# A change to a kernel

A Trainium2 kernel in Tile for eight cores. Each change is traced through the code before it is run; then its result is given, and at the end why.

## The inputs

From the reference program:

~~~python
kernel_name = 'mk_seq_postln_d1_jaxref_r8_814f01'
~~~

The reference program's inputs, by name, type and shape, before any split over the cores:

~~~text
L0_attn_x: bfloat16 [16, 512, 128]
L0_attn_Wq: bfloat16 [128, 1024]
L0_attn_Wk: bfloat16 [128, 1024]
L0_attn_Wv: bfloat16 [128, 1024]
L0_attn_Wg: bfloat16 [128, 1024]
L0_attn_Wo: bfloat16 [1024, 128]
L0_ffn_lin0_w: bfloat16 [128, 128]
L0_ffn_lin0_b: bfloat16 [128]
L0_ffn_swi1_w1: bfloat16 [128, 128]
L0_ffn_swi1_b1: bfloat16 [128]
L0_ffn_swi1_w2: bfloat16 [128, 128]
L0_ffn_swi1_b2: bfloat16 [128]
L0_ffn_gate_w: bfloat16 [8, 128]
L0_ffn_exp_w1: bfloat16 [8, 128, 128]
L0_ffn_exp_w3: bfloat16 [8, 128, 128]
L0_ffn_exp_w2: bfloat16 [8, 128, 128]
L0_ffn_sh_w1: bfloat16 [128, 256]
L0_ffn_sh_w3: bfloat16 [128, 256]
L0_ffn_sh_w2: bfloat16 [256, 128]
L0_ffn_lin1_w: bfloat16 [128, 128]
L0_ffn_lin1_b: bfloat16 [128]
L0_ffn_swi2_w1: bfloat16 [128, 128]
L0_ffn_swi2_b1: bfloat16 [128]
L0_ffn_swi2_w2: bfloat16 [128, 128]
L0_ffn_swi2_b2: bfloat16 [128]
~~~

## The kernel

This version passes the check below.

~~~python
import numpy as np
import ml_dtypes
import concourse.bass as bass
from concourse import mybir
BF = mybir.dt.bfloat16
FH = mybir.dt.float16
F32 = mybir.dt.float32
U16 = mybir.dt.uint16
ALU = mybir.AluOpType
AF = mybir.ActivationFunctionType
T = 512
D = 128
H = 8
G = 4
NC = 4
NE = 8
CORES = ("core_a", "core_b", "hbm")
LOW = (1, 2, 4, 8, 16)
def input_shard_spec():
    return {"L0_attn_x": (CORES, None, None)}
def _tables():
    p = np.arange(128)
    ident = np.eye(128, dtype=np.float32)
    place = np.zeros((128, 4, 128), np.float32)
    for j in range(4):
        place[32 * j:32 * j + 32, j, 32 * j:32 * j + 32] = np.eye(32)
    diag = np.tile(np.eye(32, dtype=np.float32), (4, 1))
    bf = np.concatenate([ident, place.reshape(128, 512), diag], axis=1).astype(ml_dtypes.bfloat16)
    masks = np.zeros((128, len(LOW), 16), np.uint16)
    s = p % 32
    for li, h in enumerate(LOW):
        for j in range(16):
            blk = j // h
            masks[:, li, j] = (s // (2 * h) == blk) & (s % (2 * h) < h)
    return bf, masks.reshape(128, -1)
def kernel(tc, ins, outs):
    nc = tc.nc
    out = outs[0]
    V, S, P, Y = nc.vector, nc.scalar, nc.gpsimd, nc.sync
    MM = nc.tensor.matmul
    tab_bf, tab_m = _tables()
    d_bf = nc.inline_tensor(tab_bf, name="tab_bf")
    d_m = nc.inline_tensor(tab_m, name="tab_m")
    from contextlib import ExitStack
    with ExitStack() as es:
        es.enter_context(tc.block(name="body", schedule_with_timeline_sim=True))
        cp = es.enter_context(tc.sbuf_pool(name="const", bufs=1))
        wp = es.enter_context(tc.sbuf_pool(name="work", bufs=2))
        pp = es.enter_context(tc.psum_pool(name="ps", bufs=2))
        xt = cp.tile([128, 2, NC, D], BF, name="xt")
        xin = ins["L0_attn_x"]
        def load_x(s):
            Y.dma_start(out=xt[:, s], in_=xin[s].rearrange("(c p) d -> p c d", p=128))
        load_x(0)
        tb = cp.tile([128, 128 + 512 + 32], BF, name="tb")
        S.dma_start(out=tb[:], in_=d_bf[:, :])
        mk = cp.tile([128, len(LOW), 16], U16, name="mk")
        ident = tb[:, 0:128]
        place = tb[:, 128:640].rearrange("p (j m) -> p j m", j=4)
        dmask = tb[:, 640:672]
        def load(name, eng, shape=None, pat=None, **kw):
            ap = ins[name]
            if pat:
                src = ap.rearrange(pat, **kw)
            else:
                src = ap[tuple(slice(None) for _ in ap.shape)]
            t = cp.tile(list(src.shape), BF, name="w_" + name)
            eng.dma_start(out=t[:], in_=src)
            return t
        wk = load("L0_attn_Wk", Y)
        wq = load("L0_attn_Wq", S)
        wg = load("L0_attn_Wg", Y)
        S.dma_start(out=mk[:].rearrange("p l j -> p (l j)"), in_=d_m[:, :])
        load_x(1)
        wv = load("L0_attn_Wv", Y)
        wo = load("L0_attn_Wo", S, pat="(h v) d -> v h d", v=128)
        lin0 = load("L0_ffn_lin0_w", Y)
        s1w1 = load("L0_ffn_swi1_w1", Y)
        s1w2 = load("L0_ffn_swi1_w2", Y)
        gw = load("L0_ffn_gate_w", Y)
        ew1 = load("L0_ffn_exp_w1", Y, pat="e d h -> d e h")
        ew3 = load("L0_ffn_exp_w3", Y, pat="e d h -> d e h")
        ew2 = load("L0_ffn_exp_w2", Y, pat="e h d -> h e d")
        shw1 = load("L0_ffn_sh_w1", Y)
        shw3 = load("L0_ffn_sh_w3", Y)
        shw2 = load("L0_ffn_sh_w2", Y, pat="(a h) d -> h a d", h=128)
        lin1 = load("L0_ffn_lin1_w", Y)
        s2w1 = load("L0_ffn_swi2_w1", Y)
        s2w2 = load("L0_ffn_swi2_w2", Y)
        bcol = cp.tile([128, 4], BF, name="bcol")
        for i, n in enumerate(("lin0_b", "swi1_b1", "swi1_b2", "lin1_b")):
            Y.dma_start(out=bcol[:, i:i + 1], in_=ins["L0_ffn_" + n].rearrange("(p o) -> p o", o=1))
        brow = cp.tile([1, 2, D], BF, name="brow")
        for i, n in enumerate(("swi2_b1", "swi2_b2")):
            Y.dma_start(out=brow[:, i, :], in_=ins["L0_ffn_" + n].rearrange("(o d) -> o d", o=1))
        ones = cp.tile([128, 128], BF, name="ones")
        V.memset(ones[:], 1.0)
        mhalf = cp.tile([128, 32], F32, name="mhalf")
        V.memset(mhalf[:], -0.5)
        bcf = cp.tile([128, 4], F32, name="bcf")
        S.activation(bcf[:, 0:1], mhalf[:, 0:1], AF.Sigmoid)
        xT = cp.tile([128, 2, T], BF, name="xT")
        def transpose_x(s):
            tp = pp.tile([128, T], BF, name="tp", tag="low", bufs=2)
            for c in range(NC):
                nc.tensor.transpose(tp[:, c * 128:(c + 1) * 128], xt[:, s, c, :], ident)
            V.tensor_copy(xT[:, s, :], tp[:])
        transpose_x(0)
        wvo = cp.tile([128, H, D], BF, name="wvo")
        def make_wvo():
            wvT = cp.tile([128, H, D], BF, name="wvT")
            for hh in range(2):
                tp = pp.tile([128, T], BF, name="tp", tag="low", bufs=2)
                for j in range(4):
                    h = hh * 4 + j
                    nc.tensor.transpose(tp[:, j * 128:(j + 1) * 128], wv[:, h * 128:(h + 1) * 128], ident)
                V.tensor_copy(wvT[:, hh * 4:hh * 4 + 4, :].rearrange("p h d -> p (h d)"), tp[:])
            for hh in range(2):
                ps = pp.tile([128, 4, D], F32, name="wvops", tag="A", bufs=2)
                for j in range(4):
                    MM(ps[:, j, :], wvT[:, hh * 4 + j, :], wo[:, hh * 4 + j, :], start=True, stop=True)
                V.tensor_copy(wvo[:, hh * 4:hh * 4 + 4, :], ps[:])
        def project(s, gr, st, first):
            q = wp.tile([128, T, G], BF, name="q", bufs=4)
            k = wp.tile([128, T, G], BF, name="k", bufs=4)
            al = wp.tile([128, T, G], FH, name="al", bufs=4)
            sqk = wp.tile([128, T, G], BF, name="sqk", bufs=3)
            sqq = wp.tile([128, T, G], BF, name="sqq", bufs=3)
            st.update(q=q, k=k, al=al, sqk=sqk, sqq=sqq)
            n = 0
            todo = [(k, wk, AF.Copy), (q, wq, AF.Copy), (al, wg, AF.Sigmoid)]
            if not first:
                todo = todo[2:] + [todo[1], todo[0]]
            for dst, w, f in todo:
                for j in range(G):
                    tag = "A" if first and n % 2 else "proj"
                    n += 1
                    ps = pp.tile([128, T], F32, name="proj", tag=tag, bufs=2)
                    h = gr * G + j
                    MM(ps[:], w[:, h * 128:(h + 1) * 128], xT[:, s, :], start=True, stop=True)
                    if first and dst is k:
                        V.tensor_copy(dst[:, :, j], ps[:])
                    else:
                        S.activation(dst[:, :, j], ps[:], f)
                        if not first and dst is not al:
                            S.activation((sqk if dst is k else sqq)[:, :, j], ps[:], AF.Square)
                    if j % 2:
                        yield
                if dst is q and not first:
                    norms(st, "q")
        def unit_q(st):
            q, rb = st["q"], wp.tile([128, NC, G], BF, name="rb")
            V.tensor_copy(rb[:], st["rq"][:])
            for j in range(G):
                ps = pp.tile([128, T], F32, name="rqb", tag="proj", bufs=2)
                for c in range(NC):
                    MM(ps[:, c * 128:(c + 1) * 128], rb[:, c, j:j + 1].to_broadcast([128, 128]), ident, start=True, stop=True)
                V.tensor_tensor(q[:, :, j], q[:, :, j], ps[:], ALU.mult)
        def norms(st, x):
            sq = st["sq" + x]
            ps = pp.tile([128, NC, G], F32, name="ssps", tag="low", bufs=2)
            for c in range(NC):
                for g in range(G):
                    MM(ps[:, c, g:g + 1], sq[:, c * 128:(c + 1) * 128, g], ones[:, 0:1], start=True, stop=True)
            ss = wp.tile([128, NC, G], F32, name="ss" + x)
            V.tensor_scalar(ss[:], ps[:], 1e-24, None, ALU.max)
            r = wp.tile([128, NC, G], F32, name="r" + x, bufs=4)
            P.tensor_tensor(r[:].rearrange("p c g -> p (c g)"), ss[:].rearrange("p c g -> p (c g)"), mhalf[:, 0:NC * G], ALU.pow)
            st["r" + x] = r
        def obank(name, c, tags=("o", "proj")):
            tag = tags[c % 2]
            return pp.tile([128, G, D], F32, name=name, tag=tag, bufs=1 if tag == "o" else 2)
        def values(s, gr, st):
            v = wp.tile([128, NC, G, D], BF, name="v")
            st["v"] = v
            r = st["rk"]
            for c in range(NC):
                ps = obank("vps", c, ("o", "proj") if st["first"] else ("A", "A"))
                MM(ps[:], xT[:, s, c * 128:(c + 1) * 128], wvo[:, gr * G:(gr + 1) * G, :], start=True, stop=True)
                V.tensor_tensor(v[:, c], ps[:], r[:, c, :].unsqueeze(2).to_broadcast([128, G, D]), ALU.mult)
                yield
        OFF = {(0, 1): 0, (2, 3): 1, (0, 2): 2, (0, 3): 3, (1, 2): 4, (1, 3): 5}
        def attend(st):
            q, k, al = st["q"], st["k"], st["al"]
            Q = wp.tile([128, T, G], BF, name="Q")
            pw = {1: al}
            for h in (2, 4, 8, 16, 32, 64, 128):
                pw[h] = wp.tile([128, T // h, G], FH, name="P%d" % h)
            ad = wp.tile([128, G, NC, 32], BF, name="ad")
            A = wp.tile([128, G, NC, 128], BF, name="A")
            off = wp.tile([128, G, 6, 128], BF, name="off")
            st.update(A=A, off=off)
            if not st["first"]:
                unit_q(st)
            V.tensor_tensor(Q[:], q[:], al[:], ALU.mult)
            for h in (1, 2, 4, 8, 16, 32, 64):
                Pe = pw[h][:].rearrange("p (n two) g -> p n two g", two=2)
                P.tensor_tensor(pw[2 * h][:], Pe[:, :, 0, :], Pe[:, :, 1, :], ALU.mult)
            ps = pp.tile([128, G, NC, 32], F32, name="low0", tag="low", bufs=2)
            for g in range(G):
                for c in range(NC):
                    for j in range(4):
                        t0 = c * 128 + 32 * j
                        MM(ps[32 * j:32 * j + 32, g, c, :], k[:, t0:t0 + 32, g], q[:, t0:t0 + 32, g], start=True, stop=True,
                           tile_position=(0, 32 * j))
            V.tensor_tensor(ad[:].rearrange("p g c j -> p (g c) j"), ps[:].rearrange("p g c j -> p (g c) j"),
                            dmask.unsqueeze(1).to_broadcast([128, G * NC, 32]), ALU.mult)
            yield
            def up(h):
                Pe = pw[h][:].rearrange("p (n two) g -> p n two g", two=2)
                n = T // (2 * h)
                Qv = Q[:].rearrange("p (n two h) g -> p n two h g", two=2, h=h)
                Kv = k[:].rearrange("p (n two h) g -> p n two h g", two=2, h=h)
                q0 = {64: 1, 128: 1}.get(h, 0)
                k1 = {64: 3, 128: 1}.get(h, n)
                if h == 1:
                    V.tensor_tensor(Qv[:, :, 1, 0, :], Qv[:, :, 1, 0, :], Pe[:, :, 0, :], ALU.mult)
                    V.tensor_tensor(Kv[:, :, 0, 0, :], Kv[:, :, 0, 0, :], Pe[:, :, 1, :], ALU.mult)
                else:
                    V.tensor_tensor(Qv[:, q0:, 1, :, :], Qv[:, q0:, 1, :, :],
                                    Pe[:, q0:, 0, :].unsqueeze(2).to_broadcast([128, n - q0, h, G]), ALU.mult)
                    V.tensor_tensor(Kv[:, :k1, 0, :, :], Kv[:, :k1, 0, :, :],
                                    Pe[:, :k1, 1, :].unsqueeze(2).to_broadcast([128, k1, h, G]), ALU.mult)
            if st["first"]:
                P.tensor_tensor(st["sqq"][:], q[:], q[:], ALU.mult)
            for li, h in enumerate(LOW):
                ps = pp.tile([128, G, NC, 16], F32, name="low", tag="low", bufs=2)
                for g in range(G):
                    for c in range(NC):
                        for j in range(4):
                            t0 = c * 128 + 32 * j
                            rhs = Q[:, t0:t0 + 32, g].rearrange("p (n two h) -> p n two h", two=2, h=h)[:, :, 1, :]
                            MM(ps[32 * j:32 * j + 32, g, c, :], k[:, t0:t0 + 32, g], rhs, start=True, stop=True,
                               tile_position=(0, 32 * j))
                n = 16 // h
                adv = ad[:].rearrange("p g c (n two h) -> p (g c) n two h", two=2, h=h)[:, :, :, 1, :]
                V.copy_predicated(
                    adv,
                    mk[:, li, :].rearrange("p (n h) -> p n h", h=h).unsqueeze(1).to_broadcast([128, G * NC, n, h]),
                    ps[:].rearrange("p g c (n h) -> p (g c) n h", h=h))
                up(h)
                if h == 2:
                    norms(st, "k")
                if h == 8 and st["first"]:
                    norms(st, "q")
                yield
            if not st["first"]:
                yield from values(st["s"], st["gr"], st)
            res = st.get("res")
            dg = []
            for g in range(G):
                ps = pp.tile([128, NC, 128], F32, name="Aps", tag="A", bufs=2)
                for j in range(4):
                    MM(ps[:, :, 32 * j:32 * j + 32], place[:, j, :], ad[:, g], start=(j == 0), stop=True, skip_group_check=True)
                dg.append(ps)
                for c in range(NC):
                    for b in (0, 64):
                        t0 = c * 128 + b
                        MM(ps[b:b + 32, c, b + 32:b + 64], k[:, t0:t0 + 32, g], Q[:, t0 + 32:t0 + 64, g], start=False, stop=True,
                           tile_position=(0, b), skip_group_check=True)
                S.activation(A[:, g], ps[:], AF.Copy)
            up(32)
            yield
            for g2 in range(2):
                ps = pp.tile([128, 2, NC, 64], F32, name="A64", tag="A", bufs=2)
                for gg in range(2):
                    g = g2 * 2 + gg
                    for c in range(NC):
                        t0 = c * 128
                        MM(ps[0:64, gg, c, :], k[:, t0:t0 + 64, g], Q[:, t0 + 64:t0 + 128, g], start=True, stop=True)
                S.activation(A[0:64, 2 * g2:2 * g2 + 2, :, 64:128], ps[0:64], AF.Copy)
            up(64)
            yield
            v = st.get("v")
            def acc(c, lhsT, i):
                MM(res[:, c, :], lhsT, v[:, i, g, :], start=False, stop=True, skip_group_check=True)
            if res is not None:
                for c in range(NC):
                    for g in range(G):
                        acc(c, A[:, g, c, :], c)
            for g2 in range(2):
                ps = pp.tile([128, 2, 2, 128], F32, name="o128", tag="A", bufs=2)
                for gg in range(2):
                    g = g2 * 2 + gg
                    for b in range(2):
                        t0 = b * 256
                        MM(ps[:, gg, b, :], k[:, t0:t0 + 128, g], Q[:, t0 + 128:t0 + 256, g], start=True, stop=True)
                S.activation(off[:, 2 * g2:2 * g2 + 2, 0:2, :], ps[:], AF.Copy)
            up(128)
            yield
            if res is not None:
                for c in (1, 3):
                    for g in range(G):
                        acc(c, off[:, g, OFF[(c - 1, c)], :], c - 1)
            for g in range(G):
                ps = pp.tile([128, 2, 256], F32, name="o256", tag="A", bufs=2)
                for b in range(2):
                    MM(ps[:, b, :], k[:, b * 128:(b + 1) * 128, g], Q[:, 256:512, g], start=True, stop=True)
                S.activation(off[:, g, 2:6, :].rearrange("p b t -> p (b t)"), ps[:].rearrange("p b t -> p (b t)"), AF.Copy)
            yield
            if res is not None:
                for c in (2, 3):
                    for g in range(G):
                        for i in range(2):
                            acc(c, off[:, g, OFF[(i, c)], :], i)
                yield
        def outputs(st, res, c0, c1, tags):
            A, off, v, r = st["A"], st["off"], st["v"], st["rq"]
            for c in range(c0, c1):
                ps = obank("ops", c, tags)
                for g in range(G):
                    for i in range(c + 1):
                        lhsT = A[:, g, c, :] if i == c else off[:, g, OFF[(i, c)], :]
                        MM(ps[:, g, :], lhsT, v[:, i, g, :], start=(i == 0), stop=(i == c))
                ob = wp.tile([128, G, D], BF, name="ob", bufs=5)
                V.tensor_tensor(ob[:], ps[:], r[:, c, :].unsqueeze(2).to_broadcast([128, G, D]), ALU.mult)
                for g in range(G):
                    MM(res[:, c, :], ident, ob[:, g, :], start=False, stop=True, skip_group_check=True)
                yield
        def layernorm(src, dst, n, on_act):
            st = wp.tile([128, NC, 6], F32, name="st", bufs=3)
            mv = wp.tile([128, NC, 2], F32, name="mv", bufs=3)
            for c in range(n):
                V.bn_stats(st[:, c, :], src[:, c, :])
            for c in range(n):
                V.bn_aggr(mv[:, c, :], st[:, c, :])
            ve = wp.tile([128, NC], F32, name="ve", bufs=3)
            V.tensor_scalar(ve[:, 0:n], mv[:, 0:n, 1], 1e-5, None, ALU.add)
            rs = wp.tile([128, NC], F32, name="rs", bufs=3)
            P.tensor_tensor(rs[:, 0:n], ve[:, 0:n], mhalf[:, 0:n], ALU.pow)
            if on_act:
                nm = wp.tile([128, NC], F32, name="nm", bufs=3)
                V.scalar_tensor_tensor(nm[:, 0:n], mv[:, 0:n, 0], -1.0, rs[:, 0:n], ALU.mult, ALU.mult)
            for c in range(n):
                if on_act:
                    S.activation(dst[:, c, :], src[:, c, :], AF.Identity, bias=nm[:, c:c + 1], scale=rs[:, c:c + 1])
                else:
                    V.tensor_scalar(dst[:, c, :], src[:, c, :], mv[:, c, 0:1], rs[:, c:c + 1], ALU.subtract, ALU.mult)
        gwT = cp.tile([128, NE], BF, name="gwT")
        def ffn(x1, n, tags, pool_sc, key):
            N = n * 128
            tb2, tb1, tby = tags
            nb = dict(proj=2, low=2, A=2, o=1, res=1)
            cnt = [0]
            def p2():
                if n > 2:
                    return [pp.tile([128, N], F32, name="fps%d" % i, tag=tb2, bufs=nb[tb2])[:] for i in range(2)]
                tag = tb2[cnt[0] % len(tb2)]
                cnt[0] += 1
                t = pp.tile([128, 2, N], F32, name="fp2", tag=tag, bufs=nb[tag])
                return t[:, 0, :], t[:, 1, :]
            def p1(dt=F32):
                return pp.tile([128, N], dt, name="fp1", tag=tb1, bufs=nb[tb1])
            def wt(name, bufs=2, dt=BF):
                return wp.tile([128, T], dt, name=name, bufs=bufs)[:, 0:N]
            tp = p1(BF)
            for c in range(n):
                nc.tensor.transpose(tp[:, c * 128:(c + 1) * 128], x1[:, c, :], ident)
            x1T = wt("x1T")
            V.tensor_copy(x1T, tp[:])
            a = p1()
            MM(a[:], lin0[:], x1T, start=True, stop=True)
            h0 = wt("h0")
            S.activation(h0, a[:], AF.Identity, bias=bcf[:, 0:1])
            a = p2()
            MM(a[0], s1w1[:], h0, start=True, stop=True)
            MM(a[1], s1w2[:], h0, start=True, stop=True)
            sl = wt("sl", 5)
            S.activation(sl, a[0], AF.Silu, bias=bcf[:, 1:2])
            h1 = wt("h1")
            V.scalar_tensor_tensor(h1, a[1], bcf[:, 2:3], sl, ALU.add, ALU.mult)
            yield
            lg = pp.tile([128, n, NE], F32, name="lg", tag=tb1, bufs=nb[tb1])
            for c in range(n):
                MM(lg[:, c, :], h1[:, c * 128:(c + 1) * 128], gwT[:], start=True, stop=True)
            rt = lambda name, w=NE, dt=F32: wp.tile([128, NC, w], dt, name=name)[:, 0:n, :]
            lgs = rt("lgs")
            V.tensor_copy(lgs, lg[:])
            m8 = rt("m8")
            for c in range(n):
                V.max(m8[:, c, :], lgs[:, c, :])
            dl = rt("dl")
            V.tensor_tensor(dl, lgs, m8[:, :, 0:1].to_broadcast([128, n, NE]), ALU.subtract)
            th = rt("th")
            S.activation(th, dl, AF.Tanh, scale=0.5)
            keep = rt("keep")
            V.tensor_tensor(keep, lgs, m8[:, :, 3:4].to_broadcast([128, n, NE]), ALU.is_ge)
            den = rt("den")
            V.tensor_scalar(den, th, -1.0, 1.0, ALU.mult, ALU.add)
            V.reciprocal(den, den)
            ex = rt("ex")
            V.scalar_tensor_tensor(ex, th, 1.0, den, ALU.add, ALU.mult)
            V.tensor_tensor(ex, ex, keep, ALU.mult)
            sm = wp.tile([128, NC], F32, name="sm")[:, 0:n]
            V.tensor_reduce(sm, ex, mybir.AxisListType.X, ALU.add)
            rc = wp.tile([128, NC], F32, name="rc")[:, 0:n]
            V.reciprocal(rc, sm)
            cw = rt("cw", NE, BF)
            V.tensor_tensor(cw, ex, rc.unsqueeze(2).to_broadcast([128, n, NE]), ALU.mult)
            yield
            y = pp.tile([128, N], F32, name="y", tag=tby, bufs=nb[tby])
            order = [NE, NE + 1] + list(range(NE))
            for k, e in enumerate(order):
                a = p2()
                if e < NE:
                    MM(a[0], ew1[:, e, :], h1, start=True, stop=True)
                    MM(a[1], ew3[:, e, :], h1, start=True, stop=True)
                    w2 = ew2[:, e, :]
                else:
                    b = e - NE
                    MM(a[0], shw1[:, b * 128:(b + 1) * 128], h1, start=True, stop=True)
                    MM(a[1], shw3[:, b * 128:(b + 1) * 128], h1, start=True, stop=True)
                    w2 = shw2[:, b, :]
                sl = wt("sl", 5)
                S.activation(sl, a[0], AF.Silu)
                if e < NE:
                    cb = p1()
                    for c in range(n):
                        MM(cb[:, c * 128:(c + 1) * 128], cw[:, c, e:e + 1].to_broadcast([128, 128]), ident, start=True, stop=True)
                    cs = wt("cs", 4)
                    S.activation(cs, cb[:], AF.Copy)
                m = wt("m", 4)
                V.tensor_tensor(m, a[1], sl, ALU.mult)
                if e < NE:
                    sc = wt("sc", 4)
                    (P if pool_sc(e) else V).tensor_tensor(sc, cs, m, ALU.mult)
                    m = sc
                MM(y[:], w2, m, start=(k == 0), stop=(k == NE + 1))
                yield
            yb = wt("yb")
            S.activation(yb, y[:], AF.Copy)
            a = p1()
            MM(a[:], lin1[:], yb, start=True, stop=True)
            h2 = wt("h2")
            S.activation(h2, a[:], AF.Identity, bias=bcf[:, 3:4])
            a = p2()
            h2v = h2.rearrange("d (p c) -> d p c", c=n)
            x1v = x1T.rearrange("d (p c) -> d p c", c=n)
            for b, w in ((0, s2w1), (1, s2w2)):
                MM(a[b], ones[0:1, :], brow[:, b, :].unsqueeze(1).to_broadcast([1, n, D]), start=True, stop=True, skip_group_check=True)
                for c in range(n):
                    MM(a[b][:, c * 128:(c + 1) * 128], h2v[:, :, c], w[:], start=False, stop=True, skip_group_check=True)
            sl = wt("sl", 5)
            S.activation(sl, a[0], AF.Silu)
            pr = wt("pr")
            V.tensor_tensor(pr, a[1], sl, ALU.mult)
            xr = pp.tile([128, n, D], F32, name="xr", tag=tb1, bufs=nb[tb1])
            for c in range(n):
                MM(xr[:, c, :], x1v[:, :, c], ident, start=True, stop=True, skip_group_check=True)
            MM(xr[:].rearrange("p c d -> p (c d)"), ident, pr, start=False, stop=True, skip_group_check=True)
            layernorm(xr, fin[key].rearrange("p (c d) -> p c d", d=D), n, False)
            yield
        PARTS = ((0, 0, 4), (1, 0, 2), (1, 2, 2))
        every = [cp.tile([128, 8, n * D], BF, name="every%d" % i) for i, (_, _, n) in enumerate(PARTS)]
        fin = [cp.tile([128, n * D], BF, name="fin%d" % i)[:] for i, (_, _, n) in enumerate(PARTS)]
        def late_setup():
            transpose_x(1)
            yield
            make_wvo()
            yield
            tp = pp.tile([128, T], BF, name="tp", tag="low", bufs=2)
            nc.tensor.transpose(tp[:, 0:NE], gw[:], ident[0:NE, 0:NE])
            V.tensor_copy(gwT[:], tp[:, 0:NE])
            V.tensor_copy(bcf[:], bcol[:])
            yield
        def run(*gens):
            gens = list(gens)
            while gens:
                for g in list(gens):
                    if next(g, gens) is gens:
                        gens.remove(g)
        def chain(*parts):
            for p in parts:
                yield from p()
        def prep(s, gr, st, first=False):
            yield from project(s, gr, st, first)
            if first:
                V.tensor_tensor(st["sqk"][:], st["k"][:], st["k"][:], ALU.mult)
            yield
        def attn(s, gr, st):
            st.update(s=s, gr=gr)
            yield from attend(st)
            if st["first"]:
                yield from values(s, gr, st)
        def start_res(s, tag, bufs):
            res = pp.tile([128, NC, D], F32, name="res", tag=tag, bufs=bufs)
            MM(res[:].rearrange("p c d -> p (c d)"), ident, xt[:, s].rearrange("p c d -> p (c d)"), start=True, stop=True,
               skip_group_check=True)
            return res
        def outs_ln(res, sts, c0, c1, x1, tags):
            for a in zip(*[outputs(st, res, c0, c1, tags) for st in sts]):
                yield
            layernorm(res[:, c0:c1], x1[:], c1 - c0, True)
            yield
        def new_x1(n):
            return wp.tile([128, NC, D], BF, name="x1", bufs=3)[:, 0:n, :]
        def send(i):
            s, c0, n = PARTS[i]
            with tc.collective(replica_groups=[list(range(8))], shared_outs=[every[i][:]], sems=1) as cc:
                (recv,) = cc.sems
                cc.remote_dma_broadcast_einops(every[i][:], fin[i], remote_sem=recv, repeat="R p f -> S p R f")
                cc.wait_inc(recv, 16, acquire=[every[i][:]])
            ov = out.rearrange("(r two) (c0 p c) d -> two c0 p r (c d)", two=2, p=128, c=n)[s, c0 // n]
            for hh, eng in ((0, Y), (1, S)):
                eng.dma_start(out=ov[:, 4 * hh:4 * hh + 4], in_=every[i][:, 4 * hh:4 * hh + 4, :])
        sts = [dict(first=i < 2) for i in range(4)]
        def steps(gen, n):
            for _ in range(n):
                if next(gen, gen) is gen:
                    return
                yield
        HALF = 5
        at = [attn(i // 2, i % 2, sts[i]) for i in range(4)]
        run(prep(0, 0, sts[0], True))
        run(steps(at[0], HALF), prep(0, 1, sts[1], True))
        run(late_setup())
        run(at[0], steps(at[1], HALF), prep(1, 0, sts[2]))
        run(at[1], steps(at[2], HALF), prep(1, 1, sts[3]))
        res0 = start_res(0, "res", 1)
        x10 = new_x1(4)
        run(outs_ln(res0, sts[:2], 0, 4, x10, ("o", "proj")))
        res1 = start_res(1, "low", 2)
        sts[2]["res"] = sts[3]["res"] = res1
        run(at[2], at[3])
        run(ffn(x10, 4, ("proj", "o", "res"), lambda e: True, 0))
        xa, xb = new_x1(2), new_x1(2)
        layernorm(res1[:, 0:2], xa, 2, True)
        layernorm(res1[:, 2:4], xb, 2, True)
        send(0)
        run(ffn(xa, 2, (("low", "proj"), "A", "res"), lambda e: e % 2, 1),
            ffn(xb, 2, (("proj", "low"), "A", "o"), lambda e: e % 2, 2))
        send(1)
        send(2)
~~~

## The check

Each version is built for the chip and then run in the instruction-level simulator with its race detector on. The run must end, and the outputs must be finite and agree with the reference within bounds. A version can fail by a data race, a semaphore race, a deadlock, NaN or inf, wrong values, a read of memory that it has not written, or a refusal by the build. The simulator fills memory that was never written with NaN and refuses most reads of bytes that still belong to an earlier tile. Tile gives a tile its slot at its first write; tiles of one tag take their slots in the order in which the code first writes them, while other ready work may be reordered; a deadlock over slots is found when the kernel is built. The race detector takes semaphore waits and drains, with what follows from them, as order. Queue order serves between TensorE's matmuls and transposes, except in the row-tile case below; on another engine it does not order a compute instruction's write after an earlier compute instruction's read, whatever the distance. It also counts as data races, when nothing orders them, two engines on one PSUM bank and 32-partition quadrant, reads included; two matmuls from different row tiles of one tiling mode into one bank and quadrant; and two Pool instructions in which different Q7 cores both read or both write the same 16 partitions, the cores being counted from each operand's start partition. A wait on an engine's compute instruction covers its earlier compute instructions. Most reads of SBUF or PSUM bytes last written under another tensor's name are refused, padding included.

## Change 1, to the kernel above

~~~diff
--- before.py
+++ after.py
@@ -222,7 +222,7 @@
                     V.tensor_tensor(Kv[:, :k1, 0, :, :], Kv[:, :k1, 0, :, :],
                                     Pe[:, :k1, 1, :].unsqueeze(2).to_broadcast([128, k1, h, G]), ALU.mult)
             if st["first"]:
-                P.tensor_tensor(st["sqq"][:], q[:], q[:], ALU.mult)
+                S.activation(st["sqq"][:].rearrange("p t g -> p (t g)"), q[:].rearrange("p t g -> p (t g)"), AF.Square)
             for li, h in enumerate(LOW):
                 ps = pp.tile([128, G, NC, 16], F32, name="low", tag="low", bufs=2)
                 for g in range(G):
@@ -454,8 +454,6 @@
         every = [cp.tile([128, 8, n * D], BF, name="every%d" % i) for i, (_, _, n) in enumerate(PARTS)]
         fin = [cp.tile([128, n * D], BF, name="fin%d" % i)[:] for i, (_, _, n) in enumerate(PARTS)]
         def late_setup():
-            transpose_x(1)
-            yield
             make_wvo()
             yield
             tp = pp.tile([128, T], BF, name="tp", tag="low", bufs=2)
@@ -494,6 +492,9 @@
             yield
         def new_x1(n):
             return wp.tile([128, NC, D], BF, name="x1", bufs=3)[:, 0:n, :]
+        def tx1():
+            transpose_x(1)
+            yield
         def send(i):
             s, c0, n = PARTS[i]
             with tc.collective(replica_groups=[list(range(8))], shared_outs=[every[i][:]], sems=1) as cc:
@@ -512,20 +513,20 @@
         HALF = 5
         at = [attn(i // 2, i % 2, sts[i]) for i in range(4)]
         run(prep(0, 0, sts[0], True))
-        run(steps(at[0], HALF), prep(0, 1, sts[1], True))
+        run(steps(at[0], HALF), chain(lambda: prep(0, 1, sts[1], True), tx1, lambda: prep(1, 0, sts[2])))
         run(late_setup())
-        run(at[0], steps(at[1], HALF), prep(1, 0, sts[2]))
-        run(at[1], steps(at[2], HALF), prep(1, 1, sts[3]))
+        run(at[0], steps(at[1], HALF), prep(1, 1, sts[3]))
+        run(at[1], steps(at[2], HALF))
         res0 = start_res(0, "res", 1)
         x10 = new_x1(4)
         run(outs_ln(res0, sts[:2], 0, 4, x10, ("o", "proj")))
         res1 = start_res(1, "low", 2)
         sts[2]["res"] = sts[3]["res"] = res1
         run(at[2], at[3])
-        run(ffn(x10, 4, ("proj", "o", "res"), lambda e: True, 0))
         xa, xb = new_x1(2), new_x1(2)
         layernorm(res1[:, 0:2], xa, 2, True)
         layernorm(res1[:, 2:4], xb, 2, True)
+        run(ffn(x10, 4, ("proj", "o", "res"), lambda e: True, 0))
         send(0)
         run(ffn(xa, 2, (("low", "proj"), "A", "res"), lambda e: e % 2, 1),
             ffn(xb, 2, (("proj", "low"), "A", "o"), lambda e: e % 2, 2))
~~~

### Trace

1. The diff, in order.
 - Hunk 1: `sqq` for the first two groups comes from a ScalarE Square over a flattened `[128, 2048]` view instead of a Pool multiply.
 - Hunk 2: `late_setup` loses `transpose_x(1)`.
 - Hunk 3: a new generator `tx1` wraps `transpose_x(1)`.
 - Hunk 4: `prep(1,0,sts[2])` moves into the second run after `prep(0,1)` and `tx1`; `prep(1,1)` moves one run earlier; `run(at[1], steps(at[2], HALF))` loses its prep; the ffn for x10 moves behind the two `layernorm(res1…)` calls. Among the tags touched: proj, A, low, q, k, al, sqk, sqq, rq, x1, st, mv, ve, rs, nm.

2. Square operands. `q` is `[128, T, G]` bf16 and contiguous, so "p t g -> p (t g)" is legal, 2048 elements. ScalarE reads and writes SBUF. `AF.Square` is already used in `project`. Readers of `sqq` are `norms(st,"q")` at h == 8, written later in code. `q` in the first groups is not altered: `unit_q` runs only when not first. Closed.

3. Does `xT[:,1]` get written before its first read? In `chain`, `tx1` is consumed after prep(0,1) ends and before prep(1,0) begins its matmuls. `chain` calls `p()` lazily, and `xt[:,1]` comes from `load_x(1)` earlier. `ident` is loaded. `tx1` is defined before the runs. Closed.

4. Does anything in prep(1,0) need `late_setup`? `project` with first False uses wg, wq, wk, xT and `norms(st,"q")`, which needs `ones`, `mhalf`, and a low slot. None is `wvo`, `gwT` or the full `bcf`. Closed.

5. Slots of q, k, al: bufs=4, four groups, one tile of each per group: no rotation. `sqk` and `sqq` have bufs=3 with four groups. Fourth user is prep(1,1), now in the run with at[0] remaining and steps(at[1],5). Question: does it wait on a slot whose release is later in code? Slot 0 belongs to sts[0]; sqk[0] is read by `norms(st,"k")` at h == 2, and sqq[0] at h == 8.

6. Count at[0]. Yields: 1 after ad, then LOW h=1,2,4,8,16 give yields 2 to 6. HALF=5 calls to next reach the yield after h=8, so both norms of sts[0] are emitted in the second run. Thus slot 0's readers precede prep(1,1) in code. `steps` runs five nexts, then ends, and at[0] is really shared. sqk[3] first write follows in code. Closed.

7. In run two, prep(1,0) is third user of sqk and second of sqq: sqk, sqq have three slots, so free. For sts[1], `sqq` is written in at[1] by the Square, whereas sts[2]'s `sqq` is written in prep(1,0), before at[1] starts. First-write order of sqq: sts[0] (at[0], run two), sts[2], sts[1] (run four's third run), sts[3]. In the third run, at[1] writes Square on its second next; prep(1,1) writes al during its first two nexts, then sqq at q. Order there: at[0], at[1], prep(1,1) per round: at[1]'s second next comes in round two, before prep(1,1)'s q in round three. So sts[1] third, sts[3] fourth, taking sts[0]'s slot, released by step 6. Closed.

8. sqk first writes: sts[0] by V in prep, sts[1] V in prep(0,1), sts[2], sts[3]. sts[3] takes sts[0]'s slot. Closed.

9. `rq`, `rk`: bufs=4, one of each per group. `ssq`/`ssk` bufs=2, short-lived: consumed by the adjacent pow. Closed.

10. `Q`, `A`, `off`, `P%d`, `ad`: bufs=2, allocated in attend; `v`: bufs=2, allocated in `values`. at[2] formerly started as steps(at[2],HALF) in the at[1] run. Now `run(at[1], steps(at[2], HALF))` writes the same order. at[2]'s Q takes at[0]'s slot, done. A and off of sts[0] are read in `outputs`, after; at[2]'s first write to A is past HALF, after outs_ln. v[2] too. Unaltered.

11. PSUM banks: proj 2, A 2, low 2, o 1, res 1 make 8, unchanged. In run two at[0] uses low in LOW steps; prep(0,1) first alternates proj and A; tx1 uses low for one bf16 tile, copied out at once. prep(1,0) uses proj, plus low in norms. All short.

12. The ffn move. res0 sits in "res", last read by the layernorm before. ffn(x10) uses proj, o, res. res1 is in "low", bufs 2, now released before ffn rather than after. Nothing in x10's ffn uses low. Layernorms of res1 follow run(at[2], at[3]), so they read the finished sum. x1 bufs=3: x10, xa, xb are three tiles; no reuse. st, mv, ve, rs, nm bufs=3: x10, xa, xb take three, then ffn's layernorm takes x10's, whose reads are past. Closed.

13. `send(0)` reads fin[0], written by ffn(x10) directly before it. SBUF: no new tile. `xa` is read only by the later ffn. Closed.

14. ScalarE Square and the later overwrite of sqq by sts[3]: sts[1]/sts[0] readers are TensorE; Tile draws those waits. Forecast: a pass; the riskiest access is sqq rotation with three slots, closed by `if h == 8 and st["first"]` falling inside HALF.

Verdict before the run: it passes the check (chance of passing: 87 in 100).

### Result

The version passed the check.

## Why change 1 passed

A near version read memory that it had not written, or went out of bounds:

~~~text
concourse.bass_interp.WorkerFailure: Worker process crashed during simulation: 1 (exit code 1), 2 (exit code 1), 3 (exit code 1), 4 (exit code 1), 5 (exit code 1), 6 (exit code 1), 7 (exit code 1), 8 (exit code 1)
Worker 1 raised RuntimeError: Attempt to read data for sbuf tensor xT_161 (id: 32) accessed memory that's uninitialized
(The other workers' errors are in this exception's `raised`, and on stderr.)
~~~

From that version to this one:

~~~diff
--- before.py
+++ after.py
@@ -455,6 +455,4 @@
         fin = [cp.tile([128, n * D], BF, name="fin%d" % i)[:] for i, (_, _, n) in enumerate(PARTS)]
         def late_setup():
-            transpose_x(1)
-            yield
             make_wvo()
             yield
@@ -495,4 +493,7 @@
         def new_x1(n):
             return wp.tile([128, NC, D], BF, name="x1", bufs=3)[:, 0:n, :]
+        def tx1():
+            transpose_x(1)
+            yield
         def send(i):
             s, c0, n = PARTS[i]
@@ -513,5 +514,5 @@
         at = [attn(i // 2, i % 2, sts[i]) for i in range(4)]
         run(prep(0, 0, sts[0], True))
-        run(steps(at[0], HALF), chain(lambda: prep(0, 1, sts[1], True), lambda: prep(1, 0, sts[2])))
+        run(steps(at[0], HALF), chain(lambda: prep(0, 1, sts[1], True), tx1, lambda: prep(1, 0, sts[2])))
         run(late_setup())
         run(at[0], steps(at[1], HALF), prep(1, 1, sts[3]))
~~~

The easiest place to break is the first read of `xT[:, 1]`. `project(1, 0, sts[2])` multiplies `MM(ps[:], w[:, h * 128:(h + 1) * 128], xT[:, s, :], start=True, stop=True)` with s = 1, and it now runs in the second `run`, before `run(late_setup())`.

The only writer of that half is `V.tensor_copy(xT[:, s, :], tp[:])` inside `transpose_x(1)`. The near version left this call in `late_setup` and put `prep(1, 0, sts[2])` directly behind `prep(0, 1, sts[1], True)`. The matmul then stood in the code before the write, so no dependency existed for Tile to wait on. The run stopped with "Attempt to read data for sbuf tensor xT_161 (id: 32) accessed memory that's uninitialized". The message names the tensor, not the half; it can only be half 1, since `transpose_x(0)` writes all of half 0 earlier.

This version places `tx1` between the two preps. `chain` calls its parts in turn: `prep(0, 1)` takes seven yields, the eighth step issues `transpose_x(1)`, and the ninth begins `prep(1, 0)`. The write precedes the read in code, and Tile orders the pair. The deciding rule comes from the code and the message: the part of a tile that a matmul reads must be written, in the order traced, before that read. In the starting kernel `late_setup` held the call and ran before any `prep(1, …)`.

On a chip. No chip run of this version is shown, and a pass in the simulator leaves that open.

The trace in hindsight. Step 3 decided it: it asked who writes `xT[:,1]` before its first read and closed it with the place of `tx1` between the two preps in `chain`, which is the point on which the near version failed. No step's conclusion is false, but the run that step 7 calls the third is the fourth call of `run`, since `run(late_setup())` is the third.

The recount agrees: five `next` calls leave `at[0]` after h = 8, and `sqq` is first written for groups 0, 2, 1, 3. Step 14 named the `sqq` rotation as the riskiest access; it is sound, but the near run shows the `xT` order to be the place where a version did break. The pass also agrees with step 12 on the three layernorm slots, though step 12 wrongly counts `nm` among the tiles that rotate: the layernorm in `ffn` passes `on_act` as False and writes no `nm`.

To carry over. When a generator that consumes a tile is moved to an earlier `run`, find the one call that writes that tile, slice by slice, and check that it still comes first in the traced order, because Tile cannot wait for a write that comes later in the code.
